# A change to a kernel

A Trainium2 kernel in Tile. Each change is traced through the code before it is run; then its result is given, and at the end why.

## The inputs

The reference program's inputs, by name, type and shape:

~~~text
x: float32 [4, 512, 64, 64]
L0_conv_w_qkv: float32 [192, 512]
L0_conv_w_out: float32 [512, 64]
L0_conv_scale: float32 [1]
L1_conv_router_w: float32 [8, 512]
L1_conv_router_b: float32 [8]
L1_conv_w1: float32 [8, 128, 512, 1, 1]
L1_conv_w2: float32 [8, 128, 128, 3, 3]
L1_conv_w3: float32 [8, 512, 128, 1, 1]
L1_conv_g1: float32 [128]
L1_conv_b1: float32 [128]
L1_conv_m1: float32 [128]
L1_conv_v1: float32 [128]
L1_conv_g2: float32 [128]
L1_conv_b2: float32 [128]
L1_conv_m2: float32 [128]
L1_conv_v2: float32 [128]
L1_conv_g3: float32 [512]
L1_conv_b3: float32 [512]
L1_conv_m3: float32 [512]
L1_conv_v3: float32 [512]
L2_conv_Wq: float32 [64, 512]
L2_conv_bq: float32 [64]
L2_conv_Wk: float32 [64, 512]
L2_conv_bk: float32 [64]
L2_conv_Wv: float32 [512, 512]
L2_conv_bv: float32 [512]
L2_conv_gamma: float32 [1]
L3_conv_w_proj: float32 [1024, 512]
L3_conv_b_proj: float32 [1024]
L3_conv_discount: float32 [512]
L3_conv_gamma: float32 [1]
~~~

## The kernel

This version passes the check below. Parts that the changes do not touch are left out, as marked.

~~~python
from contextlib import ExitStack
import concourse.bass as bass
import concourse.tile as tile
from concourse import mybir
from concourse.masks import make_identity
from concourse._compat import with_exitstack
F32 = mybir.dt.float32
AF = mybir.ActivationFunctionType
ALU = mybir.AluOpType
AX = mybir.AxisListType
PSUM = bass.MemoryType.PSUM
B, C, H, W = 4, 512, 64, 64
P = 128
HW = H * W
NB = 512
NBLK = HW // NB
ROWS = NB // W
KC = C // P
D = 64
NT = HW // P
TPB = NB // P
NPAIR = NBLK // 2
E = 8
NPIECE = KC + 9 + KC
PW = W + 2
BIG = (H + 2) * PW
G1, B1, M1, V1, G2, B2, M2, V2 = range(8)
G3, B3, M3, V3 = 8, 12, 16, 20
BQK, BPROJ, DISC, RB, SCALE, GAM2, GAM3 = 24, 25, 33, 37, 45, 46, 47
# ... lines 30 to 35 stand in the diff
                experts, wqk_t, wv_t, bv, wproj_t, prm, out):
    nc = tc.nc
    const = ctx.enter_context(tc.tile_pool(name="const", bufs=1))
    wlate = ctx.enter_context(tc.tile_pool(name="wlate", bufs=1))
    xpool = ctx.enter_context(tc.tile_pool(name="xpool", bufs=5))
    bigp = ctx.enter_context(tc.tile_pool(name="bigp", bufs=3))
    fourp = ctx.enter_context(tc.tile_pool(name="fourp", bufs=6))
    blkp = ctx.enter_context(tc.tile_pool(name="blkp", bufs=7))
    small = ctx.enter_context(tc.tile_pool(name="small", bufs=2))
    ps = ctx.enter_context(tc.tile_pool(name="ps", bufs=2, space=PSUM))
    def pair_psum(name):
        return ps.tile([P, 2, NB], F32, tag="s", name=name, bufs=3)
    def bank(name, shape=(P, NB)):
        return ps.tile(list(shape), F32, tag="acc", name=name)
    def four(name):
        return fourp.tile([P, 2, NB], F32, tag="four", name=name)
    def block(name, shape=(P, NB)):
        return blkp.tile(list(shape), F32, tag="blk", name=name)
    def flat(t):
        return t.rearrange("p h n -> p (h n)")
    def late_weights(src, shape, name):
# ... lines 57 to 72 stand in the diff
        return prm_sb[:, i:i + n]
    wout_sb = const.tile([P, C], F32, tag="wout", name="wout_sb")
    for h in range(2):
        nc.sync.dma_start(wout_sb[h * D:(h + 1) * D, :], wout_t)
    router_sb = const.tile([P, KC, E], F32, tag="router", name="router_sb")
    nc.sync.dma_start(router_sb, router_t.rearrange("(kc p) e -> p kc e", p=P))
    wqk_sb = const.tile([P, KC, 2 * D], F32, tag="wqk", name="wqk_sb")
    nc.sync.dma_start(wqk_sb, wqk_t.rearrange("(kc p) o -> p kc o", p=P))
    wv_sb = const.tile([P, KC, C], F32, tag="wv", name="wv_sb")
    nc.sync.dma_start(wv_sb, wv_t.rearrange("(kc p) o -> p kc o", p=P))
    bv_sb = const.tile([P, C], F32, tag="bv", name="bv_sb")
    nc.sync.dma_start(bv_sb, bv.to_broadcast([P, C]))
    nc.gpsimd.tensor_scalar(wv_sb, wv_sb, col(GAM2), None, ALU.mult)
    nc.gpsimd.tensor_scalar(bv_sb, bv_sb, col(GAM2), None, ALU.mult)
    ident = const.tile([P, P], F32, tag="ident", name="ident")
    make_identity(nc, ident)
    ones = const.tile([P, P], F32, tag="ones", name="ones")
    nc.gpsimd.memset(ones, 1.0)
# ... lines 91 to 99 left out
    for j, n, _, _, _, v in groups:
        nc.vector.tensor_scalar(bn_v[:, j:j + n], col(v, n), 1e-5, None, ALU.add)
    nc.scalar.activation(bn_s, bn_v, AF.Sqrt)
    nc.vector.reciprocal(bn_v, bn_s)
    for j, n, g, be, m, _ in groups:
        nc.vector.tensor_tensor(bn_s[:, j:j + n], bn_v[:, j:j + n], col(g, n), ALU.mult)
        nc.vector.tensor_tensor(bn_v[:, j:j + n], bn_s[:, j:j + n], col(m, n), ALU.mult)
        nc.vector.tensor_tensor(bn_t[:, j:j + n], col(be, n), bn_v[:, j:j + n], ALU.subtract)
    stat = const.tile([P, 2, B * NPAIR], F32, tag="stat", name="stat")
    wr_sb = const.tile([P, E], F32, tag="wr", name="wr_sb")
    def router_of_values():
        wo_t = pair_psum("wo_t")
        wot_sb = block("wot_sb")
        for kc in range(KC):
            nc.tensor.transpose(wo_t[:, 0, kc * P:(kc + 1) * P], wout_sb[:, kc * P:(kc + 1) * P], ident)
        nc.vector.tensor_copy(wot_sb, wo_t[:, 0, :])
        for kc in range(KC):
            nc.tensor.matmul(wo_t[:, 1, 0:E], wot_sb[:, kc * P:(kc + 1) * P], router_sb[:, kc, :],
                             start=kc == 0, stop=kc == KC - 1)
        nc.vector.tensor_scalar(wr_sb, wo_t[:, 1, 0:E], col(SCALE), 1.0 / HW, ALU.mult, ALU.mult)
    def layer0(b, xs):
        tc.keep_in_program_order(nc.scalar.preload_act_table_set("natural_log_exp_and_others"))
        ex0 = late_weights(experts[0:KC].rearrange("n p e c -> p n e c"), [P, KC, E, P], f"ex_{b}_0")
        key = bigp.tile([P, HW], F32, tag="big", name=f"key_{b}")
        qv = bigp.tile([P, 2, NPAIR * NB], F32, tag="big", name=f"qv_{b}")
        qry = qv[:, 0, :]
        vt = qv[:, 1, :].rearrange("p (t d) -> p t d", d=D)
        ring4 = bigp.tile([P, 4, 2, NB], F32, tag="big", name=f"ring_{b}")
        ringx = xpool.tile([P, 4, 2, NB], F32, tag="x", name=f"ringx_{b}")
        ring = [ring4[:, i] for i in range(4)] + [ringx[:, i] for i in range(4)]
        ring += [four(f"ring_{b}_{i}") for i in range(8, RING)]
        pool_acc = small.tile([P, KC, NPAIR], F32, tag="pool_acc", name=f"pool_{b}")
# ... lines 132 to 136 left out
        def v_transpose(pr, vv, vsb):
            tr = vv[:, 1, :].rearrange("p (j c) -> p j c", c=P)
            for j in range(TPB):
                nc.tensor.transpose(tr[:, j, :], vsb[:, j * P:(j + 1) * P], ident)
            t0 = pr * 2 * TPB
            nc.vector.tensor_copy(
                vt[:, t0:t0 + 2 * TPB, :].rearrange("p (h j) d -> p j h d", h=2),
                tr.rearrange("p j (h d) -> p j h d", h=2))
        pend = None
        for pr in range(NPAIR):
            kq = pair_psum(f"kq_{b}_{pr}")
            project_in(kq[:, 0, :], 0, pr)
            project_in(kq[:, 1, :], D, pr)
            for h in range(2):
                n0 = (2 * pr + h) * NB
                for to in range(2):
                    nc.scalar.copy(key[to * D:(to + 1) * D, n0:n0 + NB], kq[h * D:(h + 1) * D, 0, :])
            nc.vector.tensor_copy(qry[:, pr * NB:(pr + 1) * NB], kq[:, 1, :])
            vv = pair_psum(f"vv_{b}_{pr}")
            project_in(vv[:, 0, :], 2 * D, pr)
            vsb = block(f"vsb_{b}_{pr}")
# ... lines 158 to 162 left out
        def scores(i):
            pr, kt = divmod(i, NT)
            s = pair_psum(f"s_{b}_{i}")
            for h in range(2):
                r = slice(h * D, (h + 1) * D)
# ... lines 168 to 171 left out
            if kt == 1:
                accs[pr] = four(f"acc_{b}_{pr}")
                nc.vector.tensor_tensor(accs[pr], ring[(i - 1) % RING], p, ALU.add)
            elif kt > 1:
                nc.vector.tensor_tensor(accs[pr], accs[pr], p, ALU.add)
        def values(i):
            pr, kt = divmod(i, NT)
            if kt == 0:
                avs[pr] = bank(f"av_{b}_{pr}")
# ... lines 181 to 185 left out
            if pr < NPAIR - 1:
                av = block(f"avsb_{b}_{pr}")
                nc.scalar.copy(av, avs[pr])
# ... lines 189 to 191 left out
        def sums(pr, early=True):
            av, acc = avs[pr], accs[pr]
            den = bank(f"den_{b}_{pr}")
            for h in range(2):
                nc.tensor.matmul(den[h * D:(h + 1) * D, :], ones[:, 0:D], acc[:, h, :],
                                 start=True, stop=True)
            rec = block(f"rec_{b}_{pr}")
            nc.vector.reciprocal(rec, den)
            o = block(f"o_{b}_{pr}")
            if pr >= NPAIR - 2:
                i = pr - NPAIR + 2
# ... lines 203 to 208 left out
        def sum_range(pr):
            i = b * NPAIR + pr
            nc.vector.tensor_reduce(stat[:, 0, i:i + 1], recs[pr], AX.X, ALU.add)
            nc.vector.tensor_reduce(stat[:, 1, i:i + 1], recs[pr], AX.X, ALU.min)
        def out_product(pr, m):
            y = pair_psum(f"y_{b}_{pr}_{m}")
            for h in range(2):
                r = slice(h * D, (h + 1) * D)
# ... lines 217 to 219 left out
        def add_out(pr, m, y):
            nc.vector.scalar_tensor_tensor(xs[pr][:, m, :], flat(y), col(SCALE), xs[pr][:, m, :],
                                           ALU.mult, ALU.add,
                                           accum_out=pool_acc[:, m, pr:pr + 1] if pr < NPAIR - 2 else None)
# ... lines 224 to 226 left out
        junk = four(f"junk_{b}")
        for pr in range(NPAIR - 2, NPAIR):
            for kc in range(KC):
                nc.scalar.activation(flat(junk), xs[pr][:, kc, :], AF.Copy, accum_out=pool_acc[:, kc, pr:pr + 1])
        groups = [range(i, min(i + RING // 2, NPAIR * NT)) for i in range(0, NPAIR * NT, RING // 2)]
        late = []
        for g, group in enumerate(groups):
# ... lines 234 to 240 left out
            for _ in range(2):
                if late and late[0][0] < g:
                    late.pop(0)[1]()
            for i in groups[g - 1]:
                pr = values(i)
                if pr is not None:
                    late.append((g, lambda pr=pr: sums(pr)))
                    if pr < NPAIR - 2:
                        late += [(g + 1, lambda pr=pr, m=m: out_step(pr, m)) for m in range(KC)]
        assert not [t for t in late if t[0] < len(groups) - 1], late
        pooled = small.tile([P, KC], F32, tag="pooled", name=f"pooled_{b}")
        nc.vector.tensor_reduce(pooled, pool_acc, AX.X, ALU.add)
        nc.vector.tensor_scalar(pooled, pooled, 1.0 / HW, None, ALU.mult)
        base = small.tile([P, E], F32, tag="base", name=f"base_{b}")
        nc.vector.tensor_scalar(base, router_sb[:, 0, :], pooled[:, 0:1], None, ALU.mult)
        for kc in range(1, KC):
# ... lines 257 to 259 left out
        pr = NPAIR - 1
        for i in groups[-1]:
            values(i)
        with tc.manual_schedule(engines={mybir.EngineType.DVE}):
            sums(pr, early=False)
            for m in range(KC):
                y = out_product(pr - 1, m)
                nc.scalar.activation(ring[8 + m], y, AF.Copy, scale=col(SCALE))
# ... lines 268 to 270 left out
            logit = bank(f"logit_{b}", (P, E))
            nc.tensor.matmul(logit, ones, prod, start=True, stop=True)
            rw = small.tile([P, E], F32, tag="rw", name=f"rw_{b}")
            nc.vector.tensor_tensor(rw, logit, col(RB, E), ALU.add)
            nc.scalar.activation(rw, rw, AF.Exp, scale=-1.0)
            nc.vector.tensor_scalar(rw, rw, 1.0, None, ALU.add)
            nc.vector.reciprocal(rw, rw)
            diag = four(f"diag_{b}").rearrange("p h (e c) -> p (h e) c", c=P)
            for e in range(E):
                nc.vector.tensor_scalar(diag[:, e, :], ident, rw[:, e:e + 1], None, ALU.mult)
            ys.append(out_product(pr, 2))
            add_out(pr, 0, ys[0])
            mix = bank(f"mix_{b}", (P, KC, P))
            for e in range(E):
                nc.tensor.matmul(mix, diag[:, e, :], ex0[:, :, e, :], start=e == 0, stop=e == E - 1)
            ys.append(out_product(pr, 3))
            for m in range(1, KC):
                add_out(pr, m, ys[m])
            for m in range(KC):
                xm = xs[pr - 1][:, m, :]
                nc.vector.tensor_tensor(xm, xm, flat(ring[8 + m]), ALU.add)
# ... lines 292 to 300 stand in the diff
            nc.sync.dma_start(ex[:, 0:n], experts[j:j + n].rearrange("n p e c -> p n e c"))
            acc = wc[:, j:j + n, :]
            nc.vector.tensor_scalar(acc, ex[:, 0:n, 0, :], rw[:, 0:1], None, ALU.mult)
            for e in range(1, E):
                nc.vector.scalar_tensor_tensor(acc, ex[:, 0:n, e, :], rw[:, e:e + 1], acc,
                                               ALU.mult, ALU.add)
        mix_experts(4, 3, bigp, "big")
        mix_experts(7, 3, xpool, "x")
        mix_experts(10, 3, bigp, "big")
        wl = wlate.tile([P, 2 * HW // 2], F32, tag="late", name=f"wl_{b}")
        v05 = wl[:, 0:HW // 2].rearrange("p (k n) -> p k n", k=2)
        taps = wl[:, HW // 2:HW // 2 + 15 * P].rearrange("p (k d c) -> p k d c", k=5, d=3)
        g0, g1, g2 = (wc[:, KC:KC + 9, :].rearrange("p (d x) c -> p x d c", x=3)[:, i] for i in range(3))
        u5 = g2
        part = block(f"part_{b}", (P, 4, P))[:, 0:3, :]
        nc.scalar.activation(taps[:, 0], g0, AF.Copy, scale=0.25)
        for k, c0, c1 in ((1, -1 / 6, 1 / 6), (3, 1 / 24, -1 / 12)):
            c2 = -1 / 6 if k == 1 else 1 / 6
            nc.scalar.activation(part, g0, AF.Copy, scale=c0)
# ... lines 320 to 322 left out
        h1 = bigp.tile([P, H + 2, PW], F32, tag="big", name=f"h1_{b}")
        for edge in (0, PW - 1):
            nc.gpsimd.memset(h1[:, 1:H + 1, edge:edge + 1], 0.0)
        v14 = xpool.tile([P, 4, HW // 4], F32, tag="x", name=f"v14_{b}")
        for pr in range(NPAIR):
            y = pair_psum(f"c1_{b}_{pr}")
# ... lines 329 to 332 left out
            rows = h1[:, 1 + 2 * pr * ROWS:1 + 2 * (pr + 1) * ROWS, :]
            nc.scalar.activation(rows[:, :, 1:1 + W], y.rearrange("p h (r w) -> p (h r) w", w=W), AF.Relu,
                                 bias=bn_t[:, 0:1], scale=bn_s[:, 0:1])
            d = [rows[:, :, j:j + W - 3:4] for j in range(6)]
            n0, n1 = pr * NB // 2, (pr + 1) * NB // 2
            def plane(v):
                return v.rearrange("p (r t) -> p r t", t=W // 4)
            def add(to, u, c, v):
                nc.vector.scalar_tensor_tensor(to, u, c, v, ALU.mult, ALU.add)
            t4 = block(f"t4_{b}_{pr}", (P, 2, NB // 2))
            t2 = block(f"t2_{b}_{pr}", (P, 2, NB // 2))
            tb, ta, te, td = (plane(t[:, i]) for t in (t4, t2) for i in range(2))
# ... lines 345 to 349 left out
            nc.vector.tensor_tensor(v2, ta, tb, ALU.subtract)
            nc.vector.tensor_tensor(te, d[3], d[1], ALU.subtract)
            nc.vector.tensor_tensor(td, d[4], d[2], ALU.subtract)
# ... lines 353 to 356 left out
            nc.vector.tensor_tensor(ta, d[5], d[3], ALU.subtract)
            add(v5, te, -4.0, ta)
            if pr == 1:
                mix_experts(13, 4, bigp, "big")
        def conv2(pr):
            ym = pair_psum(f"c2_{b}_{pr}").rearrange("p h (k n) -> p (h k) n", k=2)
            ye = bank(f"c2e_{b}_{pr}", (P, 2, NB // 2))
            c0, n = pr * NB // 2, W // 4
            for k, y in ((1, ym[:, 0]), (2, ym[:, 2]), (3, ym[:, 1]), (4, ym[:, 3]), (0, ye[:, 0]), (5, ye[:, 1])):
                v = v05[:, k // 5, :] if k % 5 == 0 else v14[:, k - 1, :]
                for dy in (1, 0, 2):
                    a, z = c0 + (dy - 1) * n, c0 + (dy - 1) * n + NB // 2
                    lo, hi = max(a, 0), min(z, HW // 4)
                    u = u5[:, dy, :] if k == 5 else taps[:, k, dy, :]
                    nc.tensor.matmul(y[:, lo - a:hi - a], u, v[:, lo:hi], start=dy == 1, stop=dy == 2)
            sp, dq = (block(f"{n}_{b}_{pr}", (P, 2, NB // 2)) for n in ("sp", "dq"))
            nc.scalar.copy(sp, ym[:, 2:4])
            nc.vector.tensor_tensor(dq, ym[:, 0:2], sp, ALU.subtract)
            nc.vector.tensor_tensor(sp, ym[:, 0:2], sp, ALU.add)
            yy = four(f"yy_{b}_{pr}").rearrange("p h (k n) -> p (h k) n", k=2)
# ... lines 377 to 381 left out
            h2 = four(f"h2_{b}_{pr}")
            nc.scalar.activation(flat(h2).rearrange("p (n j) -> p n j", j=4), yy.rearrange("p j n -> p n j"),
                                 AF.Relu, bias=bn_t[:, 1:2], scale=bn_s[:, 1:2])
            return h2
        def conv3(pr, h2):
            for m in range(KC):
                y = pair_psum(f"c3_{b}_{pr}_{m}")
                for h in range(2):
                    nc.tensor.matmul(y[:, h, :], wc[:, KC + 9 + m, :], h2[:, h, :], start=True, stop=True)
# ... lines 391 to 398 stand in the diff
        kts = {}
        def features(w, pair):
            z = pair_psum(f"z_{b}_{w}_{pair[0]}")
            for i, pr in enumerate(pair):
                for kc in range(KC):
                    for h in range(2):
                        nc.tensor.matmul(z[h * D:(h + 1) * D, i, :], wqk_sb[:, kc, w * D:(w + 1) * D],
                                         xs[pr][:, kc, h * NB:(h + 1) * NB], start=kc == 0, stop=kc == KC - 1)
            return lambda: softplus(w, pair, z)
        def softplus(w, pair, z):
            i = 2 * (len(kts) // 2 % 2)
            e, u = sp[:, i], sp[:, i + 1]
            pos, ln = four(f"pos_{b}_{w}_{pair[0]}"), four(f"ln_{b}_{w}_{pair[0]}")
            nc.scalar.activation(e, z, AF.Abs, bias=col(BQ2 + w))
            nc.scalar.activation(pos, z, AF.Relu, bias=col(BQ2 + w))
            nc.scalar.activation(e, e, AF.Exp, scale=-1.0)
            nc.vector.tensor_scalar(u, e, 1.0, None, ALU.add)
            nc.scalar.activation(ln, u, AF.Ln)
            nc.vector.scalar_tensor_tensor(u, u, -1.0, e, ALU.add, ALU.subtract)
            nc.vector.tensor_tensor(pos, pos, ln, ALU.add)
            for i, pr in enumerate(pair):
                if w:
                    k = block(f"k_{b}_{pr}")
                    nc.vector.scalar_tensor_tensor(k, pos[:, i, :], 1.0, u[:, i, :], ALU.mult, ALU.subtract,
                                                   accum_out=ks[:, pr:pr + 1])
                    kts[w, pr] = k
                else:
                    nc.vector.tensor_tensor(qs[:, pr, :], pos[:, i, :], u[:, i, :], ALU.subtract)
                    kts[w, pr] = None
        def key_transpose(pair):
            ktr = pair_psum(f"ktr_{b}_{pair[0]}")
            for i, pr in enumerate(pair):
                for j in range(TPB):
                    nc.tensor.transpose(ktr[:, i, j * P:(j + 1) * P], kts[1, pr][:, j * P:(j + 1) * P], ident)
            kt = four(f"kt_{b}_{pair[0]}")
            nc.vector.tensor_copy(kt, ktr)
            for i, pr in enumerate(pair):
                kts[pr] = kt[:, i, :].rearrange("p (j c) -> p j c", c=P)
        moved = []
        def move(pr, j):
            xtr = pair_psum(f"xtr_{b}_{pr}_{j}")
# ... lines 440 to 443 left out
            xt = four(f"xt_{b}_{pr}_{j}")
            (nc.scalar.copy if j % 2 or (pr > 1 and j) else nc.vector.tensor_copy)(xt, xtr)
            moved.append(xt)
        def products(pr, between=()):
            between = list(between)
            for j in range(TPB):
                t = pr * TPB + j
                if j + 2 < TPB:
                    move(pr, j + 2)
                elif between:
                    between.pop(0)()
                xt = moved.pop(0)
                for h in range(2):
                    nc.tensor.matmul(g[h * D:(h + 1) * D, :], kts[pr][:, j, h * D:(h + 1) * D], xt[:, h, :],
                                     start=t == 0, stop=t == NPAIR * TPB - 1)
        def ahead(pr):
            return [lambda j=j: move(pr, j) for j in range(2)]
        h2 = {0: conv2(0), 1: conv2(1)}
        conv3(0, h2[0])
# ... lines 463 to 469 stand in the diff
        with tc.manual_schedule(engines={mybir.EngineType.DVE}):
            key_transpose((0, 1))
            rest()
        for step in ahead(0):
            step()
        conv3(3, h2[3])
        products(0, ahead(1))
        features(1, (2, 3))()
        products(1, ahead(2))
        rest = features(0, (2, 3))
        def normed(pr):
            den = bank(f"den2_{b}_{pr}")
            nc.tensor.matmul(den, kbd, qs[:, pr, :], start=True, stop=True)
            nrm = block(f"nrm_{b}_{pr}")
            nc.vector.reciprocal(nrm, den)
            nc.vector.tensor_tensor(qs[:, pr, :], qs[:, pr, :], nrm, ALU.mult)
        with tc.manual_schedule(engines={mybir.EngineType.DVE}):
            kfold = bank(f"kfold_{b}", (P, NPAIR))
# ... lines 488 to 490 left out
            for h in range(2):
                r = slice(h * D, (h + 1) * D)
                nc.vector.tensor_scalar(kbd[r, r], ones[r, 0:D], ksum[r, :], 1e-6, ALU.mult, ALU.add)
            key_transpose((2, 3))
            rest()
        normed(0)
        products(2, ahead(3))
        normed(1)
        products(3, [lambda: normed(2)])
        g_sb = block(f"gsb_{b}", (P, C))
        nc.scalar.copy(g_sb, g)
        gk = pair_psum(f"gk_{b}")
        for kc in range(KC):
            nc.tensor.matmul(gk[:, 0, kc * P:(kc + 1) * P], g_sb[:, kc * P:(kc + 1) * P], fold,
                             start=True, stop=True)
        gt = block(f"gt_{b}", (P, KC, P))
        nc.scalar.copy(gt, gk[:, 0, :].rearrange("p (kc c) -> p kc c", c=P))
        normed(3)
        kvp = gk[:, 1, :]
        for kc in range(KC):
            nc.tensor.matmul(kvp, gt[:, kc, :], wv_sb[:, kc, :], start=kc == 0, stop=kc == KC - 1)
        kv = small.tile([P, C], F32, tag="kv", name=f"kv_{b}", bufs=1)
        nc.vector.scalar_tensor_tensor(kv, bv_sb, ksum, kvp, ALU.mult, ALU.add)
        def add_values(pr, ms=range(KC)):
            for m in ms:
                y = pair_psum(f"wv_{b}_{pr}_{m}")
                for h in range(2):
                    r = slice(h * D, (h + 1) * D)
                    nc.tensor.matmul(y[:, h, :], kv[r, m * P:(m + 1) * P], qs[r, pr, :],
# ... lines 520 to 581 stand in the diff
    fit = small.tile([P, 2], F32, tag="fit", name="fit", bufs=1)
    nc.vector.tensor_scalar(fit[:, 0:1], ends[:, 0:1], 1.0 / SUM_LO, None, ALU.is_le)
    nc.vector.tensor_scalar(fit[:, 1:2], ends[:, 1:2], 1.0 / SUM_HI, None, ALU.is_ge)
    nc.vector.tensor_tensor(fit[:, 0:1], fit[:, 0:1], fit[:, 1:2], ALU.mult)
    cnt = bank("cnt", (1, 2))
    nc.tensor.matmul(cnt, fit[:, 0:1], ones[:, 0:2], start=True, stop=True)
    nc.vector.tensor_copy(fits, cnt)
@with_exitstack
def general(ctx: ExitStack, tc: tile.TileContext, x, wqkv_t, wout_t, router_t,
                experts, wqk_t, wv_t, bv, wproj_t, prm, out):
    nc = tc.nc
    const = ctx.enter_context(tc.tile_pool(name="g_const", bufs=1))
    xpool = ctx.enter_context(tc.tile_pool(name="g_xpool", bufs=5))
    bigp = ctx.enter_context(tc.tile_pool(name="g_bigp", bufs=3))
    expp = ctx.enter_context(tc.tile_pool(name="g_expp", bufs=2))
    blkp = ctx.enter_context(tc.tile_pool(name="g_blkp", bufs=2))
# ... lines 598 to 603 left out
    def load_x(b):
        tiles = []
        for kc in range(KC):
            t = xpool.tile([P, HW], F32, tag="x", name=f"x_{b}_{kc}")
            nc.sync.dma_start(t, x[b, kc * P:(kc + 1) * P, :])
            tiles.append(t)
        return tiles
    wqkv_sb = const.tile([P, KC, 3 * D], F32, tag="wqkv", name="wqkv_sb")
    nc.scalar.dma_start(wqkv_sb, wqkv_t.rearrange("(kc p) o -> p kc o", p=P))
    xs = load_x(0)
    prm_sb = const.tile([P, NPRM], F32, tag="prm", name="prm_sb")
    nc.scalar.dma_start(prm_sb, prm)
    wout_sb = const.tile([D, C], F32, tag="wout", name="wout_sb")
# ... lines 617 to 621 left out
    wv_sb = const.tile([P, KC, C], F32, tag="wv", name="wv_sb")
    nc.scalar.dma_start(wv_sb, wv_t.rearrange("(kc p) o -> p kc o", p=P))
    bv_sb = const.tile([D, C], F32, tag="bv", name="bv_sb")
    nc.scalar.dma_start(bv_sb, bv.to_broadcast([D, C]))
    wproj_sb = const.tile([P, KC, 2 * C], F32, tag="wproj", name="wproj_sb")
    nc.scalar.dma_start(wproj_sb, wproj_t.rearrange("(kc p) o -> p kc o", p=P))
    def col(i, n=1):
        return prm_sb[:, i:i + n]
    ident = const.tile([P, P], F32, tag="ident", name="ident")
    make_identity(nc, ident)
    ones = const.tile([P, P], F32, tag="ones", name="ones")
    nc.gpsimd.memset(ones, 1.0)
# ... lines 634 to 637 left out
    for j, n, _, _, _, v in groups:
        nc.vector.tensor_scalar(bn_v[:, j:j + n], col(v, n), 1e-5, None, ALU.add)
    nc.scalar.activation(bn_s, bn_v, AF.Sqrt)
    nc.vector.reciprocal(bn_v, bn_s)
    for j, n, g, be, m, _ in groups:
        nc.vector.tensor_tensor(bn_s[:, j:j + n], bn_v[:, j:j + n], col(g, n), ALU.mult)
        nc.vector.tensor_tensor(bn_v[:, j:j + n], bn_s[:, j:j + n], col(m, n), ALU.mult)
        nc.vector.tensor_tensor(bn_t[:, j:j + n], col(be, n), bn_v[:, j:j + n], ALU.subtract)
    inner = const.tile([P, ROWS, W], F32, tag="inner", name="inner")
    nc.gpsimd.memset(inner, 1.0)
    nc.gpsimd.memset(inner[:, :, 0:1], 0.0)
    def layer0(b, xs):
        key = bigp.tile([D + 1, HW], F32, tag="big", name=f"key_{b}")
        qry = bigp.tile([D + 1, HW], F32, tag="big", name=f"qry_{b}")
        vt = bigp.tile([P, NT, P], F32, tag="big", name=f"vt_{b}")
# ... lines 653 to 655 left out
        def v_transpose(nb, vsb):
            tr = ps.tile([P, TPB, D], F32, tag="tr", name=f"vtr_{b}_{nb}")
            for j in range(TPB):
                nc.tensor.transpose(tr[:, j, :], vsb[:, j * P:(j + 1) * P], ident[:D, :D])
            nc.vector.tensor_copy(vt[:, nb * TPB:(nb + 1) * TPB, 0:D], tr)
        pend = None
        for nb in range(NBLK):
            blk = slice(nb * NB, (nb + 1) * NB)
# ... lines 664 to 669 left out
            nc.scalar.copy(key[0:D, blk], kq[0:D, :])
            nc.vector.tensor_copy(qry[0:D, blk], kq[D:P, :])
            vsb = blkp.tile([D, NB], F32, tag="t0", name=f"vsb_{b}_{nb}")
            nc.scalar.copy(vsb, vp)
# ... lines 674 to 683 left out
        def max_end(qb, mx):
            neg = small.tile([P, TPB], F32, tag="neg", name=f"neg_{b}_{qb}")
            nc.vector.tensor_reduce(neg, mx, AX.X, ALU.max, negate=True)
            tr = ps.tile([1, NB], F32, tag="tr", name=f"mtr_{b}_{qb}")
            for j in range(TPB):
                nc.tensor.transpose(tr[:, j * P:(j + 1) * P], neg[:, j:j + 1], ident)
            nc.vector.tensor_copy(qry[D:D + 1, qb * NB:(qb + 1) * NB], tr)
        def project(qb, av):
            blk = slice(qb * NB, (qb + 1) * NB)
            rec = blkp.tile([D, NB], F32, tag="t1", name=f"rec_{b}_{qb}")
# ... lines 694 to 696 left out
            def finish():
                for m in range(KC):
                    y = ps.tile([P, NB], F32, tag="tr", name=f"y_{b}_{qb}_{m}")
                    nc.tensor.matmul(y, wout_sb[:, m * P:(m + 1) * P], o, start=True, stop=True)
                    nc.vector.scalar_tensor_tensor(
                        xs[m][:, blk], y, col(SCALE), xs[m][:, blk], ALU.mult, ALU.add,
                        accum_out=pool_acc[:, m, qb:qb + 1])
            return finish
        def new_mx(qb):
            return small.tile([P, TPB, NBLK], F32, tag="mx", name=f"mx_{b}_{qb}")
# ... lines 707 to 711 left out
        for qb in range(NBLK):
            blk = slice(qb * NB, (qb + 1) * NB)
# ... lines 714 to 738 left out
    def layer1(b, xs, pool_acc):
        pooled = small.tile([P, KC], F32, tag="pooled", name=f"pooled_{b}")
        nc.vector.tensor_reduce(pooled, pool_acc, AX.X, ALU.add)
        nc.vector.tensor_scalar(pooled, pooled, 1.0 / HW, None, ALU.mult)
        prod = small.tile([P, KC, E], F32, tag="prod", name=f"prod_{b}")
        logit = ps.tile([P, E], F32, tag="tr", name=f"logit_{b}")
        for kc in range(KC):
            nc.vector.tensor_scalar(prod[:, kc, :], router_sb[:, kc, :], pooled[:, kc:kc + 1], None, ALU.mult)
            nc.tensor.matmul(logit, ones, prod[:, kc, :], start=kc == 0, stop=kc == KC - 1)
        rw = small.tile([P, E], F32, tag="rw", name=f"rw_{b}")
        nc.vector.tensor_tensor(rw, logit, col(RB, E), ALU.add)
        nc.scalar.activation(rw, rw, AF.Sigmoid)
        wc = bigp.tile([P, NPIECE, P], F32, tag="big", name=f"wc_{b}")
        for j in range(NPIECE):
# ... lines 753 to 758 left out
        h1 = bigp.tile([P, H + 2, PW], F32, tag="big", name=f"h1_{b}")
        nc.gpsimd.memset(h1[:, 0, :], 0.0)
        nc.gpsimd.memset(h1[:, H + 1, :], 0.0)
        nc.gpsimd.memset(h1[:, 1:H + 1, 0:1], 0.0)
        nc.gpsimd.memset(h1[:, 1:H + 1, PW - 1:PW], 0.0)
        h2 = bigp.tile([P, HW], F32, tag="big", name=f"h2_{b}")
        for nb in range(NBLK):
            blk = slice(nb * NB, (nb + 1) * NB)
# ... lines 767 to 769 left out
            nc.scalar.activation(h1[:, 1 + nb * ROWS:1 + (nb + 1) * ROWS, 1:1 + W],
                                 y.rearrange("p (r w) -> p r w", w=W), AF.Relu,
                                 bias=bn_t[:, 0:1], scale=bn_s[:, 0:1])
        for nb in range(NBLK):
            y = mm_psum(f"c2_{b}_{nb}")
            for t in range(9):
                dy, dx = divmod(t, 3)
                nc.tensor.matmul(y.rearrange("p (r w) -> p r w", w=W), wc[:, KC + t, :],
                                 h1[:, nb * ROWS + dy:(nb + 1) * ROWS + dy, dx:dx + W],
                                 start=t == 0, stop=t == 8)
            nc.scalar.activation(h2[:, nb * NB:(nb + 1) * NB], y, AF.Relu,
                                 bias=bn_t[:, 1:2], scale=bn_s[:, 1:2])
        for nb in range(NBLK):
            blk = slice(nb * NB, (nb + 1) * NB)
            for m in range(KC):
# ... lines 785 to 788 left out
                nc.scalar.activation(xs[m][:, blk], xs[m][:, blk], AF.Relu, bias=bn_t[:, 2 + m:3 + m])
    def layer2(b, xs):
        qk = bigp.tile([P, HW], F32, tag="big", name=f"qk_{b}")
        ks8 = small.tile([P, NBLK], F32, tag="ks8", name=f"ks8_{b}")
        g = ps.tile([D, C], F32, tag="acc", name=f"g_{b}")
        def features(nb):
            blk = slice(nb * NB, (nb + 1) * NB)
# ... lines 796 to 799 left out
            nc.vector.tensor_scalar(pos, z, col(BQK), 0.0, ALU.add, ALU.max)
            e = blkp.tile([P, NB], F32, tag="p", name=f"e_{b}_{nb}", bufs=3)
            nc.scalar.activation(e, z, AF.Abs, bias=col(BQK))
            nc.scalar.activation(e, e, AF.Exp, scale=-1.0)
            u = blkp.tile([P, NB], F32, tag="t1", name=f"u_{b}_{nb}")
            nc.vector.tensor_scalar(u, e, 1.0, None, ALU.add)
            d = blkp.tile([P, NB], F32, tag="t2", name=f"d_{b}_{nb}")
            nc.vector.tensor_scalar(d, u, -1.0, 2.0 ** -23, ALU.add, ALU.max)
            nc.vector.reciprocal(d, d)
            ln = blkp.tile([P, NB], F32, tag="t3", name=f"ln_{b}_{nb}")
# ... lines 810 to 815 left out
        def products(nb):
            ktr = ps.tile([P, TPB, D], F32, tag="tr", name=f"ktr_{b}_{nb}")
            for j in range(TPB):
                n0 = nb * NB + j * P
                nc.tensor.transpose(ktr[:, j, :], qk[D:P, n0:n0 + P], ident[D:P, D:P])
            kt = blkp.tile([P, TPB, D], F32, tag="kt", name=f"kt_{b}_{nb}")
            nc.scalar.copy(kt, ktr)
            def move(j):
# ... lines 824 to 827 left out
                xt = blkp.tile([P, C], F32, tag="xt", name=f"xt_{b}_{nb}_{j}")
                (nc.scalar.copy if j % 2 else nc.vector.tensor_copy)(xt, xtr)
                return xt
            xt = move(0)
            for j in range(TPB):
                nxt = move(j + 1) if j + 1 < TPB else None
                t = nb * TPB + j
                nc.tensor.matmul(g, kt[:, j, :], xt, start=t == 0, stop=t == NT - 1)
                xt = nxt
# ... lines 837 to 846 left out
        nc.vector.tensor_scalar(kbc, ones[0:D, :], ksum, 1e-6, ALU.mult, ALU.add)
        g_sb = blkp.tile([D, C], F32, tag="t0", name=f"gsb_{b}")
        nc.scalar.copy(g_sb, g)
        gtr = ps.tile([P, KC, D], F32, tag="tr", name=f"gtr_{b}")
        for kc in range(KC):
# ... lines 852 to 854 left out
        kvp = ps.tile([D, C], F32, tag="acc", name=f"kvp_{b}")
        for kc in range(KC):
            nc.tensor.matmul(kvp, gt[:, kc, :], wv_sb[:, kc, :], start=kc == 0, stop=kc == KC - 1)
        kv = blkp.tile([D, C], F32, tag="kv", name=f"kv_{b}", bufs=1)
        nc.vector.scalar_tensor_tensor(kv, bv_sb, ksum, kvp, ALU.mult, ALU.add)
        nc.vector.tensor_scalar(kv, kv, prm_sb[0:D, GAM2:GAM2 + 1], None, ALU.mult)
        for nb in range(NBLK):
            blk = slice(nb * NB, (nb + 1) * NB)
            den = ps.tile([P, NB], F32, tag="tr", name=f"den_{b}_{nb}")
            nc.tensor.matmul(den, kbc, qk[0:D, blk], start=True, stop=True)
            nrm = blkp.tile([P, NB], F32, tag="t1", name=f"nrm_{b}_{nb}")
            nc.vector.reciprocal(nrm, den)
            for m in range(KC):
                y = mm_psum(f"wv_{b}_{nb}_{m}")
                nc.tensor.matmul(y, kv[:, m * P:(m + 1) * P], qk[0:D, blk], start=True, stop=True)
                t = blkp.tile([P, NB], F32, tag="t2", name=f"wvt_{b}_{nb}_{m}")
                nc.vector.tensor_tensor(t, y, nrm, ALU.mult)
                nc.gpsimd.tensor_tensor(xs[m][:, blk], xs[m][:, blk], t, ALU.add)
    def layer3(b, xs):
        def scanned(m):
            t = bigp.tile([P, W, H], F32, tag="big", name=f"cols_{b}_{m}")
            tf = t.rearrange("p w h -> p (w h)")
            tv = t.rearrange("p w h -> p h w")
            s = bigp.tile([P, H, W], F32, tag="big", name=f"rows_{b}_{m}")
            sf = s.rearrange("p h w -> p (h w)")
            for nb in range(NBLK):
                blk = slice(nb * NB, (nb + 1) * NB)
                y = mm_psum(f"ps_{b}_{m}_{nb}")
                for kc in range(KC):
                    nc.tensor.matmul(y, wproj_sb[:, kc, C + m * P:C + (m + 1) * P], xs[kc][:, blk],
                                     start=kc == 0, stop=kc == KC - 1)
                nc.scalar.activation(tv[:, nb * ROWS:(nb + 1) * ROWS, :],
                                     y.rearrange("p (h w) -> p h w", w=W), AF.Identity,
                                     bias=col(BPROJ + KC + m))
            disc = blkp.tile([P, NB], F32, tag="t0", name=f"disc_{b}_{m}")
            nc.vector.tensor_scalar(disc, inner.rearrange("p r w -> p (r w)"), col(DISC + m), None, ALU.mult)
            for nb in range(NBLK):
                blk = slice(nb * NB, (nb + 1) * NB)
                nc.vector.tensor_tensor_scan(tf[:, blk], disc, tf[:, blk], 0.0, ALU.mult, ALU.add)
            for nb in range(NBLK):
                blk = slice(nb * NB, (nb + 1) * NB)
                nc.gpsimd.tensor_copy(s[:, nb * ROWS:(nb + 1) * ROWS, :], tv[:, nb * ROWS:(nb + 1) * ROWS, :])
                nc.vector.tensor_tensor_scan(sf[:, blk], disc, sf[:, blk], 0.0, ALU.mult, ALU.add)
                nc.scalar.activation(sf[:, blk], sf[:, blk], AF.Sigmoid)
            return sf
        def gated(m, sf):
            for nb in range(NBLK):
                blk = slice(nb * NB, (nb + 1) * NB)
                y = mm_psum(f"pg_{b}_{m}_{nb}")
                for kc in range(KC):
                    nc.tensor.matmul(y, wproj_sb[:, kc, m * P:(m + 1) * P], xs[kc][:, blk],
                                     start=kc == 0, stop=kc == KC - 1)
                nc.vector.scalar_tensor_tensor(sf[:, blk], y, col(BPROJ + m), sf[:, blk], ALU.add, ALU.mult)
                nc.vector.scalar_tensor_tensor(sf[:, blk], sf[:, blk], col(GAM3), xs[m][:, blk],
                                               ALU.mult, ALU.add)
            nc.gpsimd.dma_start(out[b, m * P:(m + 1) * P, :], sf)
        sf = scanned(0)
        for m in range(KC):
            nxt = scanned(m + 1) if m + 1 < KC else None
            gated(m, sf)
            sf = nxt
    for b in range(B):
        pool_acc = layer0(b, xs)
        layer1(b, xs, pool_acc)
        nxt = load_x(b + 1) if b + 1 < B else None
        layer2(b, xs)
        layer3(b, xs)
        xs = nxt
# ... lines 923 to 931 left out
def kernel(**inputs):
# ... lines 933 to 936 left out
    def rows(v):
# ... lines 938 to 944 left out
    prm = np.concatenate(
        [rows(l1[k]) for k in ("g1", "b1", "m1", "v1", "g2", "b2", "m2", "v2", "g3", "b3", "m3", "v3")]
        + [rows(np.concatenate([a["L2_conv_bq"], a["L2_conv_bk"]])), rows(a["L3_conv_b_proj"]),
           rows(a["L3_conv_discount"]), spread(l1["router_b"]), spread(a["L0_conv_scale"]),
           spread(a["L2_conv_gamma"]), spread(a["L3_conv_gamma"])]
        + [rows(np.concatenate([a[k], a[k]])) for k in ("L2_conv_bq", "L2_conv_bk")], axis=1)
# ... lines 951 to 964 left out
    args = [nc.dram_tensor(k, v.shape, mybir.dt.from_np(v.dtype), kind="ExternalInput").ap()
            for k, v in arrays.items()]
    args.append(nc.dram_tensor("out_dram", (B, C, HW), F32, kind="ExternalOutput").ap())
# ... lines 968 to 971 left out
~~~

## The check

Each version is built for the chip and then run in the instruction-level simulator with its race detector on. The run must end, and the outputs must be finite and agree with the reference within bounds. A version can fail by a data race, a semaphore race, a deadlock, NaN or inf, wrong values, a read of memory that it has not written, or a refusal by the build. The simulator fills memory that was never written with NaN and refuses most reads of bytes that still belong to an earlier tile. Tile gives a tile its slot at its first write; tiles of one tag take their slots in the order in which the code first writes them, while other ready work may be reordered; a deadlock over slots is found when the kernel is built.

## Change 1, to the kernel above

~~~diff
--- before.py
+++ after.py
@@ -30,6 +30,7 @@
 BQ2, BK2 = 48, 49
 NPRM = 50
 RING = 12
+R2 = 2 * ROWS
 SUM_LO, SUM_HI = 1e-26, 1e30
 @with_exitstack
 def unshifted(ctx: ExitStack, tc: tile.TileContext, fits, x, wqkv_t, wout_t, router_t,
@@ -57,16 +58,13 @@
         t = wlate.tile(shape, F32, tag="late", name=name)
         nc.sync.dma_start(t, src)
         return t
-    def load_x(b):
-        tiles = []
-        for pr in range(NPAIR):
-            t = xpool.tile([P, KC, 2 * NB], F32, tag="x", name=f"x_{b}_{pr}")
-            nc.sync.dma_start(t, x[b, :, pr * 2 * NB:(pr + 1) * 2 * NB].rearrange("(kc p) n -> p kc n", p=P))
-            tiles.append(t)
-        return tiles
+    def load_pair(b, pr):
+        t = xpool.tile([P, KC, 2 * NB], F32, tag="x", name=f"x_{b}_{pr}")
+        nc.sync.dma_start(t, x[b, :, pr * 2 * NB:(pr + 1) * 2 * NB].rearrange("(kc p) n -> p kc n", p=P))
+        return t
     wqkv_sb = const.tile([P, KC, 3 * D], F32, tag="wqkv", name="wqkv_sb")
     nc.sync.dma_start(wqkv_sb, wqkv_t.rearrange("(kc p) o -> p kc o", p=P))
-    xs = load_x(0)
+    xs = [load_pair(0, pr) for pr in range(NPAIR)]
     prm_sb = const.tile([P, NPRM], F32, tag="prm", name="prm_sb")
     nc.sync.dma_start(prm_sb, prm)
     def col(i, n=1):
@@ -292,9 +290,9 @@
             sum_range(pr)
         return rw, mix
     def layer1(b, xs, rw, mix):
-        wcq = bigp.tile([P, NPIECE + 4 * NPAIR, P], F32, tag="big", name=f"wc_{b}")
+        wcq = bigp.tile([P, NPIECE + 1 + 4 * NPAIR, P], F32, tag="big", name=f"wc_{b}")
         wc = wcq[:, 0:NPIECE, :]
-        qs = wcq[:, NPIECE:, :].rearrange("p (a j) c -> p a (j c)", a=NPAIR)
+        qs = wcq[:, NPIECE + 1:, :].rearrange("p (a j) c -> p a (j c)", a=NPAIR)
         nc.scalar.copy(wc[:, 0:KC, :], mix)
         def mix_experts(j, n, pool, tag):
             ex = pool.tile([P, 4, E, P], F32, tag=tag, name=f"ex_{b}_{j}")
@@ -391,8 +389,8 @@
                 xm = xs[pr][:, m, :]
                 nc.vector.scalar_tensor_tensor(xm, flat(y), bn_s[:, 2 + m:3 + m], xm, ALU.mult, ALU.add)
                 nc.scalar.activation(xm, xm, AF.Relu, bias=bn_t[:, 2 + m:3 + m])
-        return conv2, conv3, qs
-    def layer2(b, xs, conv2, conv3, qs):
+        return conv2, conv3, wcq, qs
+    def layer2(b, xs, conv2, conv3, wcq, qs):
         ks = small.tile([P, NPAIR], F32, tag="ks", name=f"ks_{b}")
         g = bank(f"g_{b}", (P, C))
         sp = bigp.tile([P, 4, 2, NB], F32, tag="big", name=f"sp_{b}")
@@ -463,7 +461,7 @@
         h2[2] = conv2(2)
         conv3(1, h2[1])
         h2[3] = conv2(3)
-        wproj_sb = late_weights(wproj_t.rearrange("(kc p) o -> p kc o", p=P), [P, KC, 2 * C], f"wproj_{b}")
+        weights = load_quarters(b)
         features(1, (0, 1))()
         conv3(2, h2[2])
         rest = features(0, (0, 1))
@@ -520,62 +518,152 @@
                                      start=True, stop=True)
                 xm = xs[pr][:, m, :]
                 nc.vector.tensor_tensor(xm, flat(y), xm, ALU.add)
-        return normed, add_values, wproj_sb
-    def layer3(b, xs, normed, add_values, wproj_sb):
-        def scanned(m):
-            s = bigp.tile([P, HW], F32, tag="big", name=f"rows_{b}_{m}")
-            t = bigp.tile([P, W, H], F32, tag="big", name=f"cols_{b}_{m}")
-            disc = flat(four(f"disc_{b}_{m}"))
-            nc.scalar.activation(disc, ones[:, 0:1].to_broadcast([P, 2 * NB]), AF.Copy, scale=col(DISC + m))
-            nc.gpsimd.memset(disc.rearrange("p (r w) -> p r w", w=W)[:, :, 0:1], 0.0)
-            for pr in range(NPAIR):
-                if m == 0 and pr == 0:
-                    add_values(0)
-                blk = slice(pr * 2 * NB, (pr + 1) * 2 * NB)
-                y = pair_psum(f"ps_{b}_{m}_{pr}")
+        return add_values, weights, wcq
+    def load_quarters(b):
+        wq = wlate.tile([P, 4, 2, 2, 2 * P], F32, tag="late", name=f"wq_{b}")
+        sx = xpool.tile([P, 4, 2, 2, 2 * P], F32, tag="x", name=f"sx_{b}")
+        wr = wproj_t.rearrange("(k c p) (s m o) -> k c m p s o", c=2, p=P, s=2, m=2)
+        for q, (m, k) in enumerate(((0, 0), (0, 1), (1, 1), (1, 0))):
+            for c in range(2):
+                nc.sync.dma_start(wq[:, q, c], wr[k, c, m])
+        a11, a12, a22, a21 = (wq[:, q] for q in range(4))
+        s2, s3, s4 = (sx[:, q] for q in range(3))
+        fl = lambda t: t.rearrange("p c s o -> p (c s o)")
+        nc.vector.tensor_tensor(fl(s3), fl(a11), fl(a21), ALU.subtract)
+        nc.vector.tensor_tensor(fl(a21), fl(a21), fl(a22), ALU.add)
+        nc.vector.tensor_tensor(fl(s2), fl(a21), fl(a11), ALU.subtract)
+        nc.vector.tensor_tensor(fl(s4), fl(a12), fl(s2), ALU.subtract)
+        spare = fl(sx[:, 3]).rearrange("p (i n) -> p i n", i=2)
+        nc.gpsimd.memset(fl(sx[:, 3]).rearrange("p (w r) -> p w r", r=R2)[:, :, 0], 0.0)
+        return {1: a11, 2: a12, 3: s4, 4: a22, 5: a21, 6: s2, 7: s3}, spare
+    def layer3(b, xs, add_values, weights, wcq):
+        weights, down = weights
+        carry = wcq[:, KC * TPB:KC * TPB + 2, :].rearrange("p i (m w) -> p (i m) w", w=W)
+        others, rowsums, cols = {}, {}, {}
+        along = wcq[:, 0:KC * TPB, :].rearrange("p (m j) c -> p m (j c)", m=KC)
+        nc.gpsimd.memset(along.rearrange("p m (r w) -> p (m r) w", w=W)[:, :, 0], 0.0)
+        for m in range(KC):
+            nc.scalar.activation(along[:, m, :].rearrange("p (r w) -> p r w", w=W)[:, :, 1:],
+                                 ones[:, 0:1, None].to_broadcast([P, ROWS, W - 1]), AF.Copy, scale=col(DISC + m))
+        def set_down(j):
+            for i in range(2):
+                nc.scalar.activation(down[:, i, :].rearrange("p (w r) -> p w r", r=R2)[:, :, 1:],
+                                     ones[:, 0:1, None].to_broadcast([P, W // 2, R2 - 1]), AF.Copy,
+                                     scale=col(DISC + j + 2 * i))
+            cols["set"] = j
+        def sum_x(pr):
+            t = bigp.tile([P, 4, 2, NB], F32, tag="big", name=f"t_{b}_{pr}")
+            xv = xs[pr].rearrange("p k (h n) -> p k h n", h=2)
+            b11, b12, b21, b22 = xv[:, 0:2, 0], xv[:, 0:2, 1], xv[:, 2:4, 0], xv[:, 2:4, 1]
+            t1, t2, t3, t4 = (t[:, i] for i in range(4))
+            nc.vector.tensor_tensor(t3, b22, b12, ALU.subtract)
+            nc.vector.tensor_tensor(t2, t3, b11, ALU.add)
+            nc.vector.tensor_tensor(t1, b12, b11, ALU.subtract)
+            nc.vector.tensor_tensor(t4, b21, t2, ALU.subtract)
+            others[pr] = {1: b11, 2: b21, 3: b22, 4: t4, 5: t1, 6: t2, 7: t3}
+        class Block:
+            def __init__(self, kind, pr, j):
+                self.kind, self.pr, self.j = kind, pr, j
+                name = f"{b}_{kind}_{pr}_{j}"
+                self.name = name
+                self.x = bank(f"sx_{name}")
+                self.zy, self.done = None, set()
+                self.bias = [col(BPROJ + kind * KC + m) for m in (j, j + 2)]
+                self.e = [block(f"e{i}_{name}") for i in range(3)]
+            def product(self, k):
+                if k == 2:
+                    self.zy = pair_psum(f"zy_{self.name}")
+                y = self.x if k in (1, 6, 7, 4) else self.zy[:, 0 if k == 2 else 1, :]
+                w, v = weights[k], others[self.pr][k]
+                for c in range(2):
+                    nc.tensor.matmul(y, w[:, c, self.kind, self.j * P:(self.j + 1) * P], v[:, c, :],
+                                     start=c == 0 and k in (1, 2, 5), stop=c == 1,
+                                     skip_group_check=k not in (1, 2, 5))
+                self.done.add(k)
+                if k in (1, 6, 7):
+                    i = (1, 6, 7).index(k)
+                    nc.scalar.activation(self.e[i], y, AF.Identity, bias=self.bias[i // 2])
+                if k in (5, 7) and {5, 7} <= self.done:
+                    self.fifth()
+                elif k == 4:
+                    self.fourth()
+        class Sums(Block):
+            def fifth(self):
+                self.s = [flat(four(f"s{i}_{self.name}")) for i in range(2)]
+                nc.vector.tensor_tensor(self.s[1][:, NB:], self.zy[:, 1, :], self.e[2], ALU.add)
+            def fourth(self):
+                nc.scalar.activation(self.s[1][:, :NB], self.x, AF.Identity, bias=self.bias[1])
+            def end(self):
                 for h in range(2):
-                    if m == 0 and pr + 1 < NPAIR:
-                        add_values(pr + 1, (2 * h, 2 * h + 1))
-                    for kc in range(KC):
-                        nc.tensor.matmul(y[:, h, :], wproj_sb[:, kc, C + m * P:C + (m + 1) * P],
-                                         xs[pr][:, kc, h * NB:(h + 1) * NB], start=kc == 0, stop=kc == KC - 1)
-                nc.scalar.activation(s[:, blk], flat(y), AF.Identity, bias=col(BPROJ + KC + m))
-                nc.vector.tensor_tensor_scan(s[:, blk], disc, s[:, blk], 0.0, ALU.mult, ALU.add)
-                rows = s[:, blk].rearrange("p (h w) -> p w h", w=W)
-                r0 = pr * 2 * ROWS
-                nc.scalar.copy(t[:, :, r0:r0 + 2 * ROWS], rows)
-            tf = t.rearrange("p w h -> p (w h)")
-            for c in range(NPAIR):
-                blk = slice(c * 2 * NB, (c + 1) * 2 * NB)
-                nc.vector.tensor_tensor_scan(tf[:, blk], disc, tf[:, blk], 0.0, ALU.mult, ALU.add)
-                c0 = c * 2 * ROWS
-                nc.scalar.activation(s.rearrange("p (h w) -> p w h", w=W)[:, c0:c0 + 2 * ROWS, :],
-                                     t[:, c0:c0 + 2 * ROWS, :], AF.Sigmoid)
-            return s
-        def gated(m, s):
-            for pr in range(NPAIR):
-                blk = slice(pr * 2 * NB, (pr + 1) * 2 * NB)
-                y = pair_psum(f"pg_{b}_{m}_{pr}")
+                    nc.vector.tensor_tensor(self.s[0][:, h * NB:(h + 1) * NB], self.zy[:, h, :], self.e[h], ALU.add)
+                if cols.get("set") != self.j:
+                    set_down(self.j)
+                for i in (1, 0):
+                    m, s = self.j + 2 * i, self.s[i]
+                    for h in range(2):
+                        sh = s[:, h * NB:(h + 1) * NB]
+                        nc.vector.tensor_tensor_scan(sh, along[:, m, :], sh, 0.0, ALU.mult, ALU.add)
+                    sr = s.rearrange("p (r w) -> p w r", w=W)
+                    tf = flat(four(f"t{i}_{self.name}"))
+                    t = tf.rearrange("p (w r) -> p w r", w=W)
+                    nc.scalar.copy(t, sr)
+                    if self.pr > 0:
+                        nc.vector.scalar_tensor_tensor(t[:, :, 0], carry[:, m, :], col(DISC + m), t[:, :, 0],
+                                                       ALU.mult, ALU.add)
+                    for h in range(2):
+                        th = tf[:, h * NB:(h + 1) * NB]
+                        nc.vector.tensor_tensor_scan(th, down[:, i, :], th, 0.0, ALU.mult, ALU.add)
+                    if self.pr < NPAIR - 1:
+                        nc.scalar.copy(carry[:, m, :], t[:, :, R2 - 1])
+                    nc.scalar.activation(sr, t, AF.Sigmoid)
+                rowsums[self.pr, self.j] = self.s
+        class Gates(Block):
+            def fifth(self):
+                self.s = rowsums.pop((self.pr, self.j))
+                nc.vector.tensor_tensor(self.e[2], self.zy[:, 1, :], self.e[2], ALU.add)
+            def fourth(self):
+                s = self.s[1][:, :NB]
+                nc.vector.scalar_tensor_tensor(s, self.x, self.bias[1], s, ALU.add, ALU.mult)
+                s = self.s[1][:, NB:]
+                nc.vector.tensor_tensor(s, s, self.e[2], ALU.mult)
+                self.add_x(1)
+            def end(self):
                 for h in range(2):
-                    for kc in range(KC):
-                        nc.tensor.matmul(y[:, h, :], wproj_sb[:, kc, m * P:(m + 1) * P],
-                                         xs[pr][:, kc, h * NB:(h + 1) * NB], start=kc == 0, stop=kc == KC - 1)
-                nc.vector.scalar_tensor_tensor(s[:, blk], flat(y), col(BPROJ + m), s[:, blk], ALU.add, ALU.mult)
-                nc.vector.scalar_tensor_tensor(s[:, blk], s[:, blk], col(GAM3), xs[pr][:, m, :],
-                                               ALU.mult, ALU.add)
-                nc.sync.dma_start(out[b, m * P:(m + 1) * P, blk], s[:, blk])
-        sf = scanned(0)
-        for m in range(KC):
-            nxt = scanned(m + 1) if m + 1 < KC else None
-            gated(m, sf)
-            sf = nxt
+                    e, s = self.e[h], self.s[0][:, h * NB:(h + 1) * NB]
+                    nc.vector.tensor_tensor(e, self.zy[:, h, :], e, ALU.add)
+                    nc.vector.tensor_tensor(s, s, e, ALU.mult)
+                self.add_x(0)
+            def add_x(self, i):
+                m, s = self.j + 2 * i, self.s[i]
+                nc.vector.scalar_tensor_tensor(s, s, col(GAM3), xs[self.pr][:, m, :], ALU.mult, ALU.add)
+                nc.sync.dma_start(out[b, m * P:(m + 1) * P, self.pr * 2 * NB:(self.pr + 1) * 2 * NB], s)
+        tiles = [(pr, (pr + j) % 2) for pr in range(NPAIR) for j in range(2)]
+        between = {0: [(1, 0), (1, 1)], 1: [(1, 2), (1, 3)], 2: [(2, 0), (2, 1)], 3: [(2, 2), (2, 3)],
+                   4: [(3, 0), (3, 1)], 5: [(3, 2), (3, 3)]}
+        nxt = []
+        add_values(0)
+        sum_x(0)
+        for i in range(len(tiles) + 1):
+            blocks = [Sums(1, *tiles[i])] if i < len(tiles) else []
+            blocks += [Gates(0, *tiles[i - 1])] if i else []
+            todo = list(between.get(i, ()))
+            for n, k in enumerate((1, 2, 6, 7, 5, 4, 3) if len(blocks) > 1 else (1, 2, 6, 5, 7, 4, 3)):
+                for s in blocks:
+                    if n in (1, 3) and todo:
+                        pr, m = todo.pop(0)
+                        add_values(pr, (m,))
+                        if m == KC - 1:
+                            sum_x(pr)
+                    s.product(k)
+            for s in blocks:
+                s.end()
+            if i and i % 2 == 0 and b + 1 < B:
+                nxt.append(load_pair(b + 1, i // 2 - 1))
+        return nxt
     with tc.manual_schedule(engines={mybir.EngineType.PE}):
         for b in range(B):
             convs = layer1(b, xs, *layer0(b, xs))
-            nxt = load_x(b + 1) if b + 1 < B else None
-            tail = layer2(b, xs, *convs)
-            layer3(b, xs, *tail)
-            xs = nxt
+            xs = layer3(b, xs, *layer2(b, xs, *convs))
     ends = small.tile([P, 2], F32, tag="ends", name="ends", bufs=1)
     nc.vector.tensor_reduce(ends[:, 0:1], stat[:, 0, :], AX.X, ALU.add)
     nc.vector.tensor_reduce(ends[:, 1:2], stat[:, 1, :], AX.X, ALU.min)
~~~

### Trace

1. The hunks in order.
 - `R2 = 2 * ROWS` is 16.
 - `load_x` becomes `load_pair`, same tile shape and tag "x".
 - `wcq` grows from 33 to 34 rows of 128 floats, and `qs` starts at row 18.
 - `conv2, conv3` are now returned with `wcq`.
 - `late_weights` for wproj becomes `load_quarters`, which writes a "late" tile and an "x" tile.
 - `layer3` becomes seven-product block matrix multiplication. It uses tags "acc", "s", "blk", "four" and "big", plus views of `wcq` and `sx`.
 - The driver loop takes the next batch's tiles from `layer3`.

2. Space. `wcq` is 34*128*4 = 17408 bytes. `h1` under the same tag is 66*66*4 = 17424, so the "big" slot does not grow. `wq` and `sx` are 4*2*2*256*4 = 16384 bytes each, equal to `wl` and to an x tile.

3. Weight layout. `wr` splits 512 rows as k=2, c=2, p=128 and 1024 columns as s=2, m=2, o=256. `wr[k, c, m]` is [128, 2, 256], matching `wq[:, q, c]`. The quarter order (0,0),(0,1),(1,1),(1,0) gives a11, a12, a22, a21. Output chunk 2m+j is `self.j + 2 * i`, and s=0 is gates, s=1 sums, as in the old `C + m * P` offset.

4. Is the algebra right? S3=a11-a21 is taken before a21 is overwritten by S1=a21+a22. Then S2=S1-a11 and S4=a12-S2. On the x side T3=b22-b12, T2=T3+b11, T1=b12-b11, T4=b21-T2. Bank x collects P1, +P6, +P7, +P4.
 - C11 = P1+P2, from `e[0]` and zy bank 0.
 - C12 = (P1+P6)+P5+P3, from `e[1]` and zy bank 1 at the end.
 - C22 = (P1+P6+P7)+P5, from `e[2]` and zy bank 1 before P3.
 - C21 = the whole of x, where T4's sign makes P4 an addition.

 These are the correct products. Bias index i//2 gives row half 0 for e0 and e1, half 1 for e2.

5. Does `fifth` read zy bank 1 before P3 joins it? With one block the order is 1,2,6,5,7,4,3 and `{5, 7} <= self.done` first holds at 7. With two blocks it holds at 5. Both precede 3 in program order, so Tile's read-before-write tracking makes P3 wait for the DVE read.

6. PSUM bits. Starts occur at c==0 for k=1 (x), 2 (zy bank 0) and 5 (zy bank 1). Each accumulator is a full 2 KiB bank of its own. The Trainium skill's PSUM page says a first matmul clears bits across its bank and quadrants, and that a synchronised read in the middle of a group is allowed. k=6, 7, 4 and 3 therefore add to set bits, and no start of one group falls in another's bank.

7. PSUM slots. "acc" has two, one x per block. "s" has three: at n=1 with two blocks the writes go y, zy_S, y, zy_G. At most two zy and one y are live. The previous zys end at `s.end()`, earlier in program order. No wait points forward.

8. SBUF slots.
 - "blk": six e tiles of 7.
 - "four": the gates' two s tiles, the sums' two, and t1 and t0 make exactly 6. Is anything else held? The printed layer-2 fours (`yy`, `h2`, `kt`, `pos`, `ln`, `xt`) have their printed readers before layer 3. The next s tiles wait for output DMAs already issued. The count fits.

9. "big": `wcq` plus two t tiles. `t_2` is first written at i=3. `t_0`'s last reader is the gate block (0,1) at i=2. `t_3` at i=5 follows `t_1`'s last gate at i=4. `sum_x(1)` runs at i=1 and pair 1 is first used at i=2; `sum_x(3)` runs at i=5, first use i=6. `sp` and `h1` are past their printed readers.

10. "x": four xs and `sx` fill 5. `sx` follows `conv2(3)`, the last reader of `v14`. `load_pair(b + 1, 0)` comes at i=2 after both gates of pair 0, and at i=8 `load_pair(b + 1, 3)` follows tiles[7]=(3,0). Each replaces a tile with no later reader. The next `ringx` then takes the slot of the tag that is left after layer 3. `wq` takes "late" after `taps` and `v05` were last read by `conv2(3)`.

11. Reused bytes in `wcq`. `along` is rows 0:16, carry 16:18, qs 18:34, all disjoint. Rows 13 to 16 are conv3's weights, read by `conv3(3, h2[3])` before layer 3 in program order. Rearranging gives along [128,4,512] and carry [128,4,64].

12. Who writes the scan coefficients? The memset sets each w=0 of `along` and the activation fills [128,8,63]; together they cover 512. For `down`, the memset covers 64 positions r=0 of `sx[:, 3]`, and `set_down` fills [128,32,15] in each half. The j sequence is 0,1,1,0,0,1,1,0, and `cols.get("set") != self.j` reloads it on each change. Scans still reading the old values hold the write back through tracked dependencies.

13. Column recurrence. `t` is [64 columns, 16 rows]. For pr>0 row 0 receives carry*disc, and the scan's zero coefficient there starts the state from that sum, which is the old full-column recurrence. Carry is taken from row 15 before `t` is released, and for a given m the pr order is 0,1,2,3. pr=0 never reads carry, so no unwritten bytes are read.

14. Gates. `rowsums.pop` at i finds what `end` stored at i-1. `fourth` multiplies C21 plus bias and the stored C22; `add_x(1)` uses channel j+2, and `end` does C11 and C12. All halves of both s tiles are gated, scaled by GAM3 and stored. `add_values` completes each pair before its first product, since two pops per i are always served.

15. Operand legality. No vector instruction has two PSUM tensors. `tensor_tensor` or `scalar_tensor_tensor` mixes one zy or x operand with SBUF. All SBUF pairs start at partition 0, so the quadrant hang of the Trainium skill's VectorE page does not arise. GpSimd memsets touch SBUF only. Whether the builder accepts `ones[:, 0:1, None]` and `skip_group_check` is not shown by the printed lines.

16. Weighing. No fault was found. The riskiest access is the mid-accumulation reuse of zy bank 1. It is closed by `if k in (5, 7) and {5, 7} <= self.done`, together with k=3 standing last. The exactly full "four" tag is next, closed by the two-plus-two-plus-two count. The forecast is that the version passes, with residual risk in lines left out and in builder details.

Verdict before the run: it passes the check (chance of passing: 80 in 100).

### Result

The version passed the check. It also gave the right result on a Trainium2 chip.

## Why change 1 passed

A near version read memory that it had not written, or went out of bounds:

~~~text
RuntimeError: Attempt to read data for sbuf tensor e2_0_1_0_0_2181 (id: 142) accessed memory that's potentially conflicting with
  - nrm_0_1_2094 (line 54, id: 131)
~~~

From that version to this one:

~~~diff
--- before.py
+++ after.py
@@ -568,5 +568,5 @@
                 self.name = name
                 self.x = bank(f"sx_{name}")
-                self.zy = None
+                self.zy, self.done = None, set()
                 self.bias = [col(BPROJ + kind * KC + m) for m in (j, j + 2)]
                 self.e = [block(f"e{i}_{name}") for i in range(3)]
@@ -580,8 +580,9 @@
                                      start=c == 0 and k in (1, 2, 5), stop=c == 1,
                                      skip_group_check=k not in (1, 2, 5))
+                self.done.add(k)
                 if k in (1, 6, 7):
                     i = (1, 6, 7).index(k)
                     nc.scalar.activation(self.e[i], y, AF.Identity, bias=self.bias[i // 2])
-                elif k == 5:
+                if k in (5, 7) and {5, 7} <= self.done:
                     self.fifth()
                 elif k == 4:
@@ -649,5 +650,5 @@
             for n, k in enumerate((1, 2, 6, 7, 5, 4, 3) if len(blocks) > 1 else (1, 2, 6, 5, 7, 4, 3)):
                 for s in blocks:
-                    if n == 1 and todo:
+                    if n in (1, 3) and todo:
                         pr, m = todo.pop(0)
                         add_values(pr, (m,))
~~~

The fragile places are the first trip, when only a sums block runs, and the last, when only a gates block runs, both in the order `(1, 2, 6, 5, 7, 4, 3)`. `Sums.fifth` adds `self.e[2]` to `self.zy[:, 1, :]`, and `self.e[2]` is written only after product 7, because `i = (1, 6, 7).index(k)` gives 2 there. Product 5 stands before 7 in this order.

The line that keeps it right is `if k in (5, 7) and {5, 7} <= self.done:`, which delays `fifth` to product 7 with one block and leaves it at 5 with two, where 7 precedes.

The near version called `fifth` at `elif k == 5`, so `e2` was read before its first write. The diff's last change mends a second fault that this message does not report: with `n == 1` the one-block first trip pops only `(1, 0)`, so `add_values(1, (1,))` would never run. Its message names `e2_0_1_0_0`: batch 0, kind 1 (sums), pair 0, j 0, which is the first block of the first trip. The other tile, `nrm_0_1`, is an earlier tile of the same tag "blk".

The deciding rule comes from the check above and the message: Tile gives a slot at the first write, and the simulator refuses most reads of bytes that still belong to an earlier tile. The algebra with seven products, the full "four" tag and the carry recount correctly. The run on the chip also gave the right result.

The trace in hindsight. Step 5 decided it: it found that `fifth` first runs at 7 with one block and at 5 with two. It asked only about zy bank 1 and P3, and did not ask who writes `e[2]` before `fifth`, which is the risk that the near version met.

Step 16 is right that `k=3` standing last closes zy bank 1, but false in crediting the guard: zy bank 1 "is closed by `if k in (5, 7) and {5, 7} <= self.done`". The near version's `elif k == 5` also came before product 3, which is last in both orders. The guard closes the `e[2]` read instead.

The other numbers recount correctly. The result settles step 15's doubts about `ones[:, 0:1, None]` and `skip_group_check`, and the slot counts of steps 7 to 10, which partly leaned on left-out lines.

To carry over. When a change gives one step list two orders and fires a combining step at a fixed item, check in each order that every operand of that step, SBUF tiles as well as PSUM banks, has been written by then.
